# A change to a kernel

A Trainium2 kernel in raw Bass. Each change is traced through the code before it is run; then its result is given, and at the end why.

## The inputs

From the reference program:

~~~python
kernel_name = 'mk_sandwich_d1_jaxref_r4_667b44'
~~~

The reference program's inputs, by name, type and shape:

~~~text
L0_attn_x: float32 [2, 2048, 256]
L0_attn_Wq: float32 [1024, 256]
L0_attn_Wk: float32 [1024, 256]
L0_attn_Wv: float32 [1024, 256]
L0_attn_Wa: float32 [1024, 256]
L0_attn_ba: float32 [1024]
L0_attn_Wb: float32 [16, 256]
L0_attn_bb: float32 [16]
L0_attn_Wg: float32 [16, 256]
L0_attn_bg: float32 [16]
L0_attn_WaR: float32 [1024, 256]
L0_attn_baR: float32 [1024]
L0_attn_Wo: float32 [256, 1024]
L0_attn_ln_w: float32 [256]
L0_attn_ln_b: float32 [256]
L0_ffn_router_w: float32 [64, 256]
L0_ffn_e_bias: float32 [64]
L0_ffn_Wg: float32 [64, 256, 128]
L0_ffn_Wu: float32 [64, 256, 128]
L0_ffn_Wd: float32 [64, 128, 256]
L0_ffn_SWg: float32 [256, 256]
L0_ffn_SWu: float32 [256, 256]
L0_ffn_SWd: float32 [256, 256]
~~~

## The kernel

This version passes the check below. Parts that the changes do not touch are left out, as marked.

~~~python
import collections
from contextlib import ExitStack
import concourse.bass as bass
from concourse import mybir
ALU = mybir.AluOpType
ACT = mybir.ActivationFunctionType
F32 = mybir.dt.float32
AX_X = mybir.AxisListType.X
P = 128
C = 64
NB = 6
NW = 2
Q = 32
EPS = 1e-5
K_TINY = 1e-24
STREAMS = [(0, 0), (0, 1), (1, 0), (1, 1)]
E = 64
G = 8
SCALE = 2.5
BIG = 3.0e38
TOP = 8
TILES = 320
TABLE = TILES * P + P
BLOCKS = 32
X_RING = 6
Y_RING = 3
ROW = 256 + 1
TAIL = 5600
# ... lines 29 to 35 stand in the diff
def order_of_jobs(n, chunks):
    front, route = n + 1 < chunks, n >= 1
    def two(kind):
        return [(kind, "0"), (kind, "1")]
    ends = [("A", f"{g}{h}") for g, h in STREAMS] * front
    if n < 0:
        return ends + two("V")
    jobs = [("XT", "")] * front + two("KS") + two("a") * front + two("KR") + two("r") * front + [("BG", "")] * front
    jobs += [("RT", "")] + [("PQ", str(i)) for i in range(4)] + two("k") * front + [("RL", "")] + two("RQ")
    jobs += [("KT", f"{g}{h}") for g in range(2) for h in range(2)] + two("q") * front + [("SG", "")]
    jobs += two("Z") + two("X") + two("PR") + two("U") + two("SU") + two("NS") * front + two("O") + [("SD", "")]
    jobs += two("W") + two("RU") + ends + [("RK", "")] * route + [("OUT", "")] + two("V") * front
    return jobs
class Order:
    def __init__(self, chunks):
        self.chunks = chunks
        self.engine, self.emptied, self.done, self.before = {}, {}, {}, {}
        for table, banks in ((SMALL, NB), (WIDE, NW)):
            mine = [(n, kind, kind + i) for n in range(-1, chunks) for kind, i in order_of_jobs(n, chunks) if kind in table]
            seen = collections.Counter()
            signalled = 0
            for p, (n, kind, name) in enumerate(mine):
                seen[table[kind]] += 1
                signalled += kind not in ("O", "PR")
                self.engine[n, name] = ("" if table is SMALL else "front_", table[kind])
                self.done[n, name] = (p, signalled)
                self.before[n, name] = (mine[p - banks][0], mine[p - banks][2]) if p >= banks else None
                self.emptied[n, name] = seen[table[kind]]
    def bank(self, t, n, name):
        p = self.done[n, name][0]
        return t.ps[p % NB] if self.engine[n, name][0] == "" else t.ps[NB + p % NW]
    def base(self, name, n):
        front, routed, ahead = min(n, self.chunks - 1), max(n - 1, 0), min(n, self.chunks - 2)
        return {"res_ready": ahead, "xhat_ready": ahead, "ln_var_ready": 2 * n + 2 * ahead, "plus_made": front,
                "queries_made": front, "coef_ready": 4 * front, "sel_ready": routed}[name]
def blank_before(n):
    return min(40 * n, TILES) if n < 2 else min(64 + 8 * n, TILES)
def wait_blank(eng, t, n):
    stored = sum(blank_before(m + 1) - blank_before(m) for m in range(n % 3, n + 1, 3))
    eng.wait_ge(t.sem[f"blank{n % 3}_stored"], 16 * stored)
def need(eng, t, name, value):
    if value > 0:
        eng.wait_ge(t.sem[name], value)
def wait_done(eng, t, o, n, name):
# ... lines 80 to 87 stand in the diff
    pass
def semaphores(nc, ctx, names):
    sems = {n: ctx.enter_context(nc.semaphore(n)) for n in names}
    return sems, [sems[n] for n in names]
def alloc_shared(nc, ctx):
    t = Tensors()
    def sb(name, shape, dtype=F32):
        return ctx.enter_context(nc.sbuf_tensor(name, shape, dtype))
# ... lines 96 to 102 stand in the diff
             "N_ready", "T_ready", "inv_s_ready", "inv_r_ready", "B_ready", "BR_ready", "PR_done", "O_begun", "O_done",
             "scan_done", "log_ready", "dec_ready", "plus_made", "states_ready", "pool_link", "xf_ready",
             "x2_stored", "sh_stored", "sh_ready", "sel_ready", "rec_ready",
             "late_loaded", "zeros_stored", "tiny_ready",
             "sh_sig_ready", "sh_h_ready", "tab_stored", "tab_loaded", "tab_ready", "blank0_stored", "blank1_stored", "blank2_stored",
             "w_loaded", "xT_done", "gu_done", "hT_done", "y_done", "xT_ready", "sig_ready", "h_ready", "hT_ready", "y_ready",
             "sig_link", "h_link", "y_stored0", "y_stored1", "y_stored2", "gathered0", "gathered1", "pair_added",
             "sh_loaded0", "sh_loaded1", "x2_loaded", "fin_link", "fin_var", "fin_guess", "fin_done", "out_stored0", "out_stored1"]
    names += [f"scattered{k}" for k in range(TOP)]
    names += [f"row_loaded{i}" for i in range(X_RING)]
    t.sem, t.sems = semaphores(nc, ctx, names)
    return t
def alloc_tail(nc, ctx, t):
    def sb(name, shape, dtype=F32):
        return ctx.enter_context(nc.sbuf_tensor(name, shape, dtype))
    t.tiny = sb("tiny", [P, 3])
    t.places = sb("places", [P, BLOCKS * TOP], I32)
    t.order_i, t.tab_i = sb("order_i", [P, 3], I32), sb("tab_i", [P, 3], I32)
    t.tail = sb("tail", [P, TAIL])
    take = carve(t.tail, TAIL)
    t.x_res, t.y = take(256), take(256)
    t.xrow = [take(ROW), take(ROW)]
    t.stats, t.mv, t.ln_tmp = (take(4 * n).rearrange("p (i n) -> p i n", n=n) for n in (6, 2, 2))
    t.xfs = take(2 * P).rearrange("p (k n) -> p k n", n=P)
    t.shg, t.shu, t.shd = (take(512).rearrange("p (k n) -> p k n", n=256) for i in range(3))
    t.sh_sig, t.sh_h, t.sh_y = take(2 * P), take(2 * P), take(256)
    t.upper, t.ones_sq = take(P), take(P)
    t.rw = take(2 * E).rearrange("p (k n) -> p k n", n=E)
    (t.sel, t.sel_sum, t.place, t.score, t.sfc, t.work, t.page_at, t.room, t.page_top, t.total, t.rank, t.fresh,
     t.shift, pages0, pages1) = (take(E) for i in range(15))
    t.pages = [pages0, pages1]
    t.place8 = take(TOP)
    t.e_bias, t.top = take(E), take(E).rearrange("p (g n) -> p g n", n=8)
    t.gsum, t.gtop, t.grep, t.gmask = (take(8) for i in range(4))
# ... lines 137 to 140 left out
def alloc_attention(nc, ctx, t):
# ... lines 142 to 150 left out
    t.eye = sb("eye", [P, C])
# ... lines 152 to 157 left out
    t.S, t.R = sb("S", [P, 16, C]), sb("R", [P, 16, C])
# ... lines 159 to 182 left out
    t.kT = [sb("kT_s", [P, 16, C]), sb("kT_r", [P, 16, C])]
    t.B, t.U = sb("B", [P, 16, C]), sb("U", [P, 16, C])
# ... lines 185 to 205 left out
def blk(ap):
    return ap.rearrange("p (u n) -> p u n", n=C)
# ... lines 208 to 211 left out
def route_scores(nc, t, link):
    link(nc.vector.tensor_scalar(t.score[:], t.score[:], 1.0, None, ALU.add))
    link(nc.vector.reciprocal(t.score[:], t.score[:]))
    link(nc.vector.tensor_tensor(t.sfc[:], t.score[:], t.e_bias[:], ALU.add))
# ... lines 216 to 218 left out
    link(nc.vector.tensor_tensor(t.gsum[:], t.top[:, :, 0], t.top[:, :, 1], ALU.add))
# ... lines 220 to 226 left out
def route_best(nc, t, link):
# ... lines 228 to 230 left out
    nc.vector.tensor_tensor(t.sel_sum[:], t.sel_sum[:], t.sel[:], ALU.add).then_inc(t.sem["sel_ready"], 1)
def route_weights(nc, t, link, row):
    link(nc.vector.tensor_tensor(t.work[:], t.sel[:], t.score[:], ALU.mult))
    link(nc.vector.tensor_reduce(t.wsum[:, 0:1], t.work[:], AX_X, ALU.add))
    link(nc.vector.tensor_scalar(t.wsum[:, 1:2], t.wsum[:, 0:1], 1e-20, 1.0 / SCALE, ALU.add, ALU.mult))
    link(nc.vector.reciprocal(row[:, 256:257], t.wsum[:, 1:2]))
def route_pages(nc, t, link, ps, n):
    before, after = t.pages[(n + 1) % 2], t.pages[n % 2]
    link(nc.vector.tensor_copy(t.total[:], ps[:, E:2 * E]))
    nc.vector.tensor_tensor(t.rank[:], ps[:, 0:E], t.total[:], ALU.add)
    link(nc.vector.tensor_tensor(t.fresh[:], t.total[:], t.room[:], ALU.is_gt))
    link(nc.vector.tensor_tensor_scan(after[:], t.ones_sq[:, 0:E], t.fresh[:], before[:, E - 1:E], ALU.mult, ALU.add))
# ... lines 243 to 245 left out
    nc.vector.tensor_tensor(t.rank[:], t.rank[:], t.page_at[:], ALU.add)
    link(nc.vector.tensor_tensor(t.place[:], t.place[:], t.shift[:], ALU.mult))
    nc.vector.tensor_tensor(t.shift[:], t.shift[:], t.fresh[:], ALU.mult)
    link(nc.vector.tensor_tensor(t.place[:], t.place[:], t.rank[:], ALU.add))
    nc.vector.scalar_tensor_tensor(out=t.room[:], in0=t.fresh[:], scalar=float(P), in1=t.room[:],
                                   op0=ALU.mult, op1=ALU.add)
    link(nc.vector.scalar_tensor_tensor(out=t.place[:], in0=t.place[:], scalar=1.0, in1=t.sel[:],
                                        op0=ALU.add, op1=ALU.mult))
    link(nc.vector.tensor_tensor(t.page_at[:], t.page_at[:], t.shift[:], ALU.add))
    nc.vector.scalar_tensor_tensor(out=t.page_top[:], in0=t.page_at[:], scalar=float(P), in1=t.room[:],
                                   op0=ALU.add, op1=ALU.add)
def count_pages(nc, t, n, link):
    link(nc.vector.tensor_tensor(t.page_hit[:], over(t.pages[n % 2][:], 3), bc(t.tile_of[:], E), ALU.is_le))
    return nc.vector.tensor_tensor(t.page_seen[:], t.page_seen[:], t.page_hit[:], ALU.add)
# ... lines 260 to 266 left out
def wait_scattered(eng, t, count, which=range(TOP)):
    for k in which:
        eng.wait_ge(t.sem[f"scattered{k}"], 16 * count)
# ... lines 270 to 276 left out
def shared_up(nc, t, ps):
    for w, at in ((t.shg, 0), (t.shu, 256)):
        for half in range(2):
            for kt in range(2):
                mm = nc.tensor.matmul(ps[:, at + P * half:at + P * half + P], w[:, kt, P * half:P * half + P],
                                      t.xfs[:, kt, :], start=(kt == 0), stop=(kt == 1))
    return mm
def shared_down(nc, t, ps):
    for half in range(2):
        mm = nc.tensor.matmul(ps[:, 0:256], t.sh_h[:, P * half:P * half + P], t.shd[:, half, :],
                              start=(half == 0), stop=(half == 1))
# ... lines 288 to 293 left out
def invert_steps(nc, t, link, begin, end):
    s = t.tri
    for k in range(begin, end):
        rest = Q - 1 - k
        if k == 1:
            link(nc.vector.scalar_tensor_tensor(out=s[:, 0, 2:Q], in0=s[:, 1, 2:Q], scalar=s[:, 0, 1:2], in1=s[:, 0, 2:Q],
                                                op0=ALU.mult, op1=ALU.add))
        elif k == Q - 2:
            link(nc.vector.scalar_tensor_tensor(out=s[:, 0:k, Q - 1], in0=s[:, 0:k, k], scalar=s[:, k, Q - 1:Q],
                                                in1=s[:, 0:k, Q - 1], op0=ALU.mult, op1=ALU.add))
        else:
            step = t.step[:, 0:k * rest].rearrange("p (c i) -> p c i", i=rest)
            link(nc.vector.tensor_tensor(step, s[:, 0:k, k:k + 1].broadcast_to([P, k, rest]), over(s[:, k, k + 1:Q], k), ALU.mult))
            link(nc.vector.tensor_tensor(s[:, 0:k, k + 1:Q], s[:, 0:k, k + 1:Q], step, ALU.add))
# ... lines 308 to 310 left out
        mm = nc.tensor.matmul(ps[:, 256 * m:256 * m + 256], t.ones_pair[:, :],
                              squares[:, 512 * i + 256 * m:512 * i + 256 * m + 256], start=True, stop=True)
# ... lines 313 to 330 left out
def row_coefficients(nc, t, beta):
    for g, h in STREAMS:
        half = slice(8 * h, 8 * h + 8)
        nc.gpsimd.tensor_tensor(t.L[g][:, half, :], bc(beta[:, g, half], C), over(t.neg_strict[:], 8),
                                ALU.mult).then_inc(t.sem["coef_ready"], 1)
def attention(nc, t, chunks, X, d):
    o = Order(chunks)
    with nc.Block() as block:
        half = [slice(8 * h, 8 * h + 8) for h in range(2)]
# ... lines 340 to 371 left out
        def _(pe):
# ... lines 373 to 395 left out
            def crossed(n, name, pairs):
                banks = [begin(n, f"{name}0"), begin(n, f"{name}1")]
                for ins in four(banks, odd_unit, pairs):
                    ins.then_inc(t.sem["mm_done"], 1)
# ... lines 400 to 407 left out
            def units(n, name, h, pairs):
                products(begin(n, name), h, pairs).then_inc(t.sem["mm_done"], 1)
            def of(x):
                return lambda r, u: x[r, u, :]
            def projection(n, name, w, i):
# ... lines 413 to 418 left out
                mm.then_inc(t.sem["front_mm"], 1)
            def triangles(n):
                need(pe, t, "plus_made", o.base("plus_made", n + 1))
                for g in range(2):
                    crossed(n, f"A{g}", [(of(t.kplus[g]), of(t.kminus[g]))])
            def values(n):
                for h in range(2):
# ... lines 426 to 434 left out
                    mm.then_inc(t.sem["mm_done"], 1)
            triangles(-1)
            values(-1)
            for n in range(chunks):
                front, route, ahead = flags(n)
                if front:
# ... lines 441 to 444 left out
                    mm.then_inc(t.sem["front_mm"], 1)
                need(pe, t, "states_ready", 2 * n - 1)
                crossed(n, "KS", [(of(t.kplus[0]), of(t.S))])
# ... lines 448 to 451 left out
                need(pe, t, "states_ready", 2 * n)
                crossed(n, "KR", [(of(t.kplus[1]), of(t.R))])
                if front:
# ... lines 455 to 457 left out
                    gate_matmuls(nc, t, ps).then_inc(t.sem["front_mm"], 1)
# ... lines 459 to 462 left out
                mm.then_inc(t.sem["front_mm"], 1)
                need(pe, t, "queries_made", o.base("queries_made", n))
                for i in range(4):
# ... lines 466 to 472 left out
                    mm.then_inc(t.sem["mm_done"], 1)
# ... lines 474 to 480 left out
                mm.then_inc(t.sem["front_mm"], 1)
                for h in range(2):
                    units(n, f"RQ{h}", h, [(of(t.kminus[1]), of(t.rqplus))])
                for g in range(2):
                    for h in range(2):
                        units(n, f"KT{g}{h}", h, [(of(t.kminus[g]), lambda r, u: t.eye[r, :])])
                if front:
                    for i in range(2):
                        projection(n, f"q{i}", t.wq, i)
                ps = begin(n, "SG")
                shared_up(nc, t, ps).then_inc(t.sem["front_mm"], 1)
                pe.wait_ge(t.sem["N_ready"], n + 1)
                for g in range(2):
                    ps = begin(n, f"Z{g}")
                    for u in range(16):
                        for j in range(2):
                            top, low = slice(C * j, C * j + Q), slice(C * j + Q, C * j + C)
                            mm = nc.tensor.matmul(ps[top, Q * u:Q * u + Q], t.L[g][low, u, 0:Q], t.N[low, 16 * g + u, :],
                                                  start=True, stop=True)
                    mm.then_inc(t.sem["mm_done"], 1)
                pe.wait_ge(t.sem["T_ready"], n + 1)
                for g in range(2):
                    wait_emptied(pe, t, o, n, f"Z{g}")
                    ps = begin(n, f"X{g}")
                    for u in range(16):
                        for j in range(2):
                            top = slice(C * j, C * j + Q)
                            mm = nc.tensor.matmul(ps[top, Q * u:Q * u + Q], t.T[top, 16 * g + u, :],
                                                  t.Z[top, 16 * g + u, :], start=True, stop=True)
                    mm.then_inc(t.sem["mm_done"], 1)
                PR = [begin(n, "PR0"), begin(n, "PR1")]
                four(PR, odd_unit, [(lambda r, u: t.pq[r, 0, u, :], of(t.S))], last=False, whole=True)
                pe.wait_ge(t.sem["B_ready"], n + 1)
                wait_emptied(pe, t, o, n, "X0")
                pe.wait_ge(t.sem["inv_s_ready"], n + 1)
                crossed(n, "U", [(of(t.inv[0]), of(t.B))])
                wait_emptied(pe, t, o, n, "U1")
# ... lines 518 to 524 stand in the diff
                        ps = begin(n, f"NS{i}")
                        norm_matmul(nc, t, ps, i).then_inc(t.sem["front_mm"], 1)
                O = [begin(n, "O0"), begin(n, "O1")]
                ins = four(O, pair_unit, [(of(t.S), lambda r, u: t.pq[r, 1, u, :]), (of(t.R), of(t.rqplus)),
                                          (of(t.U), lambda r, u: t.pqT[r, u, 1, :])], last=False, whole=True)
                ins[1].then_inc(t.sem["O_begun"], 1)
                ps = begin(n, "SD")
                wait_emptied(pe, t, o, n, "SG")
                shared_down(nc, t, ps).then_inc(t.sem["front_mm"], 1)
                wait_emptied(pe, t, o, n, "X1")
                pe.wait_ge(t.sem["inv_r_ready"], n + 1)
                pe.wait_ge(t.sem["BR_ready"], 2 * n + 2)
                crossed(n, "W", [(of(t.inv[1]), of(t.BR))])
                wait_emptied(pe, t, o, n, "W1")
# ... lines 539 to 545 stand in the diff
                    ps = begin(n, "RK")
                    pe.wait_ge(t.sem["sel_ready"], o.base("sel_ready", n + 1))
                    rank_matmuls(nc, t, ps).then_inc(t.sem["front_mm"], 1)
                ps = begin(n, "OUT")
                for h in range(2):
                    wait_emptied(pe, t, o, n, f"O{h}")
                for hp in range(8):
                    both = t.V[:, 2 * hp:2 * hp + 2, :].rearrange("p b n -> p (b n)")
                    mm = nc.tensor.matmul(ps[:, 0:256], both, t.wo[:, hp, :], start=(hp == 0), stop=(hp == 7))
                mm.then_inc(t.sem["mm_done"], 1)
                if front:
                    values(n)
        @block.vector
        def _(dve):
            links = [0]
            def link(ins):
                links[0] += 1
                ins.then_inc(t.sem["dve_link"], 1)
                dve.wait_ge(t.sem["dve_link"], links[0])
            def mm(n, name):
                wait_done(dve, t, o, n, name)
                return o.bank(t, n, name)
            def ln_stats(i, src):
                link(nc.vector.bn_stats(t.stats[:, i, :], src))
                nc.vector.bn_aggr(t.mv[:, i, :], t.stats[:, i, :]).then_inc(t.sem["ln_var_ready"], 1)
            def masked(n):
                dve.wait_ge(t.sem["coef_ready"], o.base("coef_ready", n + 1))
                for g, h in STREAMS:
                    ps = mm(n, f"A{g}{h}")
                    nc.vector.tensor_tensor(even_odd(t.L[g], h), blk(ps[:, :]), even_odd(t.L[g], h),
                                            ALU.mult).then_inc(t.sem["dve_emptied"], 1)
            def running_sum(n, gate):
                dve.wait_ge(t.sem["log_ready"], 2 * n + gate + 1)
                nc.vector.tensor_tensor_scan(t.c[:, gate, :, :].rearrange("p u n -> p (u n)"), t.restart[:],
                                             t.z[:, gate, :], 0.0, ALU.mult, ALU.add).then_inc(t.sem["scan_done"], 1)
            masked(-1)
            for n in range(chunks):
# ... lines 583 to 591 left out
                nc.vector.tensor_tensor(t.y[:], t.x_res[:], t.y[:], ALU.add).then_inc(t.sem["x2_made"], 1)
# ... lines 593 to 599 left out
                for h in range(2):
                    ps = mm(n, f"KS{h}")
                    nc.vector.tensor_tensor(even_odd(t.B, h), even_odd(t.V, h), blk(ps[:, :]),
                                            ALU.subtract).then_inc(t.sem["dve_emptied"], 1)
                wait_emptied(dve, t, o, n, "KS1")
                nc.vector.tensor_tensor(t.B[:], t.B[:], bc(t.beta[n % 2][:, 0, :], C), ALU.mult).then_inc(t.sem["B_ready"], 1)
# ... lines 606 to 610 left out
                for i in range(4):
                    ps = mm(n, f"PQ{i}")
                    nc.vector.tensor_tensor(t.pqT[:, 4 * i:4 * i + 4, :, :].rearrange("p u g n -> p u (g n)"),
                                            ps[:, :].rearrange("p (u n) -> p u n", n=2 * C),
                                            over(t.pq_mask[:].rearrange("p g n -> p (g n)"), 4),
                                            ALU.mult).then_inc(t.sem["dve_emptied"], 1)
                invert_steps(nc, t, link, 15, 20)
                for h in range(2):
                    ps = mm(n, f"RQ{h}")
                    nc.vector.tensor_tensor(t.rqT[:, half[h], :], blk(ps[:, :]), over(t.pq_mask[:, 1, :], 8),
                                            ALU.mult).then_inc(t.sem["dve_emptied"], 1)
# ... lines 622 to 624 left out
                nc.vector.transpose(t.T[:].rearrange("p n c -> p c n"), t.tri[:]).then_inc(t.sem["T_ready"], 1)
                if front:
                    wait_done(dve, t, o, n, "KT11")
                    running_sum(n, 0)
                    running_sum(n, 1)
                dve.wait_ge(t.sem["sh_sig_ready"], n + 1)
                shared_hidden_on_vector(nc, t, link, mm(n, "SG")).then_inc(t.sem["front_dve"], 1)
                if route:
                    wait_emptied(dve, t, o, n, "RL")
                    route_scores(nc, t, link)
                    route_groups(nc, t, link)
                    route_best(nc, t, link)
                for h in range(2):
                    r, rest = even_odd(t.BR, h), even_odd(t.KRt, h)
                    dve.wait_ge(t.sem["PR_done"], 2 * n + h + 1)
                    ps = o.bank(t, n, f"PR{h}")
                    nc.vector.tensor_tensor(r, even_odd(t.V, h), blk(ps[:, :]),
                                            ALU.subtract).then_inc(t.sem["dve_emptied"], 1)
                    wait_emptied(dve, t, o, n, f"PR{h}")
                    link(nc.vector.tensor_scalar(r, r, -1.0, 1.0, ALU.max, ALU.min))
                    wait_emptied(dve, t, o, n, "KR1")
                    link(nc.vector.tensor_tensor(r, r, rest, ALU.subtract))
                    nc.vector.tensor_tensor(r, r, bc(t.beta[n % 2][:, 1, h:16:2], C), ALU.mult).then_inc(t.sem["BR_ready"], 1)
                if route:
                    dve.wait_ge(t.sem["sel_ready"], o.base("sel_ready", n + 1))
                    route_weights(nc, t, link, t.xrow[n % 2])
                if front:
                    keys = t.k[:].rearrange("p u n -> p (u n)")
                    dve.wait_ge(t.sem["norm_ready"], n + 1)
                    link(nc.vector.tensor_tensor(keys, keys, t.tri[:].rearrange("p c i -> p (c i)"), ALU.mult))
                    dve.wait_ge(t.sem["dec_ready"], 2 * n + 2)
                    c2 = t.c[:].rearrange("p g u n -> p g (u n)")
                    nc.vector.tensor_tensor(c2, over(keys, 2), c2, ALU.mult)
                    nc.vector.tensor_tensor(t.kplus_both[:], over(keys, 2), t.z[:], ALU.mult).then_inc(t.sem["plus_made"], 1)
# ... lines 659 to 677 stand in the diff
                    route_pages(nc, t, link, mm(n, "RK"), n)
                    dve.sem_inc(t.sem["front_dve"], 1)
                ps = mm(n, "OUT")
                dve.wait_ge(t.sem["x2_stored"], 16 * n + 16)
                nc.vector.tensor_tensor(t.y[:], ps[:, 0:256], t.res[n % 3][:], ALU.add).then_inc(t.sem["dve_emptied"], 1)
                if route:
                    if n >= 2:
                        wait_scattered(dve, t, n - 1)
                    route_record(nc, t, link, n)
                    count_pages(nc, t, n, link)
                wait_emptied(dve, t, o, n, "OUT")
        @block.scalar
        def _(act):
            links = [0]
            def link(ins):
                links[0] += 1
                ins.then_inc(t.sem["act_link"], 1)
                act.wait_ge(t.sem["act_link"], links[0])
            def mm(n, name):
                wait_done(act, t, o, n, name)
                return o.bank(t, n, name)
            def empty(n, name, dst):
                ps = mm(n, name)
                nc.scalar.copy(dst, blk(ps[:, :])).then_inc(t.sem["act_emptied"], 1)
            def front_copy(n, name, dst):
                ps = mm(n, name)
                nc.scalar.copy(dst, blk(ps[:, :])).then_inc(t.sem["front_act"], 1)
            def layer_norm(i, order, dst, src):
                tmp = t.ln_tmp[:, i, :]
                act.wait_ge(t.sem["ln_var_ready"], order)
                nc.scalar.activation(tmp[:, 0:1], t.mv[:, i, 0:1], ACT.Copy, scale=-1.0)
                link(nc.scalar.activation(tmp[:, 1:2], t.mv[:, i, 1:2], ACT.Ln, bias=t.tiny[:, 2:3]))
                link(nc.scalar.activation(tmp[:, 1:2], tmp[:, 1:2], ACT.Exp, scale=-0.5))
                link(nc.scalar.activation(tmp[:, 0:1], tmp[:, 0:1], ACT.Copy, scale=tmp[:, 1:2]))
                return nc.scalar.activation(dst, src, ACT.Identity, bias=tmp[:, 0:1], scale=tmp[:, 1:2])
            def diagonal(n, g):
                wait_emptied(act, t, o, n, f"A{g}1")
                for q in (0, 2):
                    r = slice(Q * q, Q * q + Q)
                    ins = nc.scalar.copy(t.D[r, 16 * g:16 * g + 16, :], t.L[g][r, :, 0:Q])
                ins.then_inc(t.sem["act_diag"], 1)
            def exp_gate(n, gate):
                for i in range(2):
                    ps = mm(n, f"{'ar'[gate]}{i}")
                    for m in range(4):
                        hp = 4 * i + m
                        ins = nc.scalar.activation(t.z[:, gate, P * hp:P * hp + P], ps[:, P * m:P * m + P], ACT.Exp,
                                                   bias=t.neg_bias[:, gate, hp:hp + 1], scale=-1.0)
                    ins.then_inc(t.sem["front_act"], 1)
            def log_gate(n, gate):
                wait_emptied(act, t, o, n, f"{'ar'[gate]}1")
                nc.scalar.activation(t.z[:, gate, :], t.z[:, gate, :], ACT.Ln, bias=1.0).then_inc(t.sem["log_ready"], 1)
            def decays(n, gate):
                act.wait_ge(t.sem["scan_done"], 2 * n + gate + 1)
                link(nc.scalar.activation(t.dec[:, gate, :, :], t.c[:, gate, :, :], ACT.Exp, scale=-1.0))
                nc.scalar.activation(t.c[:, gate, :, :], t.c[:, gate, :, :], ACT.Exp).then_inc(t.sem["dec_ready"], 1)
            def empty_values(n):
# ... lines 735 to 746 stand in the diff
            for n in range(chunks):
                front, route, ahead = flags(n)
                norms = o.base("ln_var_ready", n)
                need(act, t, "queries_made", o.base("queries_made", n))
                layer_norm(2, norms + 1, t.y[:, :], t.y[:, :]).then_inc(t.sem["y_normed"], 1)
                if front:
                    ps = mm(n, "XT")
                    for kt in range(2):
                        ins = nc.scalar.activation(t.xnT[:, kt, :], ps[:, P * kt:P * kt + P], ACT.Identity,
                                                   bias=t.lnb[:, kt:kt + 1], scale=t.lnw[:, kt:kt + 1])
                    ins.then_inc(t.sem["front_act"], 1)
                layer_norm(3, norms + 2, t.xrow[n % 2][:, 0:256], t.y[:, :]).then_inc(t.sem["xf_ready"], 1)
                if ahead:
                    layer_norm(0, norms + 3, t.res[(n + 2) % 3][:, :], t.x_new[:, :]).then_inc(t.sem["res_ready"], 1)
                if front:
                    exp_gate(n, 0)
                for h in range(2):
                    empty(n, f"KR{h}", even_odd(t.KRt, h))
                if front:
                    exp_gate(n, 1)
                    gate_exp(nc, t, mm(n, "BG")).then_inc(t.sem["front_act"], 1)
                    wait_emptied(act, t, o, n, "BG")
                    link(nc.scalar.activation(t.bgz[:], t.bgz[:], ACT.Ln, bias=1.0))
                    nc.scalar.activation(t.beta[(n + 1) % 2][:], t.bgz[:], ACT.Exp, scale=-1.0).then_inc(t.sem["beta_ready"], 1)
                    log_gate(n, 0)
                ps = mm(n, "RT")
                nc.scalar.copy(t.xfs[:], ps[:, 0:2 * P].rearrange("p (k n) -> p k n", n=P)).then_inc(t.sem["front_act"], 1)
                if ahead:
                    layer_norm(1, norms + 4, t.xhat[:, :], t.res[(n + 2) % 3][:, :]).then_inc(t.sem["xhat_ready"], 1)
                if front:
                    front_copy(n, "k0", t.k[:, half[0], :])
                    front_copy(n, "k1", t.k[:, half[1], :])
                    log_gate(n, 1)
                ps = mm(n, "RL")
                nc.scalar.activation(t.score[:], ps[:, 0:E], ACT.Exp, scale=-1.0).then_inc(t.sem["front_act"], 1)
                for g in range(2):
                    for h in range(2):
                        empty(n, f"KT{g}{h}", t.kT[g][:, half[h], :])
                if front:
                    front_copy(n, "q0", t.q[:, half[0], :])
                    front_copy(n, "q1", t.q[:, half[1], :])
# ... lines 788 to 794 left out
                inverse_diagonal(0)
                inverse_diagonal(1)
                for g in range(2):
                    ps = mm(n, f"Z{g}")
                    for j in range(2):
                        r = slice(C * j, C * j + Q)
                        ins = nc.scalar.copy(t.Z[r, 16 * g:16 * g + 16, :], ps[r, :].rearrange("p (u n) -> p u n", n=Q))
                    ins.then_inc(t.sem["act_emptied"], 1)
                inverse_diagonal(2)
                inverse_diagonal(3).then_inc(t.sem["inv_s_ready"], 1)
                for g in range(2):
                    ps = mm(n, f"X{g}")
                    for j in range(2):
                        r = slice(C * j, C * j + Q)
                        ins = nc.scalar.copy(t.inv[g][r, :, Q:2 * Q], ps[r, :].rearrange("p (u n) -> p u n", n=Q))
                    ins.then_inc(t.sem["act_emptied"], 1)
                if front:
                    tri = t.tri[:].rearrange("p c i -> p (c i)")
                    act.wait_ge(t.sem["T_ready"], n + 1)
                    wait_emptied(act, t, o, n, "k1")
                    nc.scalar.activation(tri, t.k[:].rearrange("p u n -> p (u n)"),
                                         ACT.Square).then_inc(t.sem["keys_squared"], 1)
                for h in range(2):
                    empty(n, f"U{h}", even_odd(t.U, h))
                if front:
                    decays(n, 0)
                    decays(n, 1)
                    for i in range(2):
                        ps = mm(n, f"NS{i}")
                        nc.scalar.activation(tri[:, 512 * i:512 * i + 512], ps[:, :], ACT.Relu,
                                             bias=t.tiny[:, 0:1]).then_inc(t.sem["front_act"], 1)
                    wait_emptied(act, t, o, n, "NS1")
                    key_norms(nc, t, link, tri)
                ps = mm(n, "SD")
                need(act, t, "sh_stored", 16 * n)
# ... lines 830 to 841 stand in the diff
                decay_state(n, 1, t.R)
                if front:
                    empty_values(n)
        @block.gpsimd
        def _(pool):
            def diagonal(n):
                for g in range(2):
                    wait_emptied(pool, t, o, n, f"A{g}1")
                    for q in (1, 3):
                        r = slice(Q * q, Q * q + Q)
                        ins = nc.gpsimd.tensor_copy(t.D[r, 16 * g:16 * g + 16, :], t.L[g][r, :, Q:2 * Q])
                    ins.then_inc(t.sem["pool_diag"], 1)
                pool.wait_ge(t.sem["pool_diag"], 2 * n + 4)
            diagonal(-1)
            for n in range(chunks):
                front, route, ahead = flags(n)
                if n >= 2:
                    pool.wait_ge(t.sem["rec_ready"], n - 1)
                    for m in range(max(n - 1, 0) if n > 2 else 0, n):
                        wait_blank(pool, t, m)
                    scatter_row(nc, t, d.table, t.xrow[(n - 1) % 2], n - 1, 0)
                    scatter_row(nc, t, d.table, t.xrow[(n - 1) % 2], n - 1, 1)
                    pool.wait_ge(t.sem["x2_made"], n + 1)
                    scatter_row(nc, t, d.table, t.xrow[(n - 1) % 2], n - 1, 2)
                    pool.wait_ge(t.sem["xf_ready"], n + 1)
                    scatter_row(nc, t, d.table, t.xrow[(n - 1) % 2], n - 1, 3)
                    pool.wait_ge(t.sem["B_ready"], n + 1)
                    scatter_row(nc, t, d.table, t.xrow[(n - 1) % 2], n - 1, 4)
                    wait_scattered(pool, t, n - 1, range(5))
                pool.wait_ge(t.sem["N_ready"], n + 1)
                for q in range(4):
                    r = slice(Q * q, Q * q + Q)
                    ins = nc.gpsimd.tensor_copy(t.inv[1][r, :, Q * (q % 2):Q * (q % 2) + Q], t.N[r, 16:32, :])
                ins.then_inc(t.sem["inv_r_ready"], 1)
                pool.wait_ge(t.sem["inv_r_ready"], n + 1)
# ... lines 877 to 880 left out
                if n >= 2:
# ... lines 882 to 885 left out
                    pool.wait_ge(t.sem["O_begun"], n + 1)
# ... lines 887 to 890 left out
def first_front(nc, t, X, d, consts, late):
    with nc.Block() as block:
        half = [slice(8 * h, 8 * h + 8) for h in range(2)]
# ... lines 894 to 907 left out
        def _(pool):
# ... lines 909 to 915 left out
            nc.gpsimd.memset(t.S[:], 0.0)
# ... lines 917 to 924 left out
            nc.gpsimd.memset(t.R[:], 0.0)
# ... lines 926 to 929 left out
            pool.wait_ge(t.sem["front_act"], 2)
# ... lines 931 to 942 left out
            pool.wait_ge(t.sem["front_act"], 3)
# ... lines 944 to 946 left out
        def _(dve):
# ... lines 948 to 954 left out
            for i, (src, dst) in enumerate(((t.x_new, t.res[0]), (t.res[0], t.xhat), (t.xrow[1], t.res[1]), (t.res[1], t.xhat))):
                if i == 3:
                    dve.wait_ge(t.sem["front_mm"], 1)
# ... lines 958 to 969 left out
            for gate in range(2):
                for i in range(2):
                    dve.wait_ge(t.sem["front_mm"], 1 + 2 * gate + i + 1)
                    nc.vector.tensor_tensor(
                        t.z[:, gate, 512 * i:512 * i + 512].rearrange("p (m n) -> p m n", n=P),
                        t.ps[2 * gate + i][:, :].rearrange("p (m n) -> p m n", n=P),
                        bc(t.gate_bias[:, gate, 4 * i:4 * i + 4], P), ALU.add).then_inc(t.sem["front_dve"], 1)
            dve.wait_ge(t.sem["restart_ready"], 1)
            for gate in range(2):
                dve.wait_ge(t.sem["log_ready"], gate + 1)
                nc.vector.tensor_tensor_scan(t.c[:, gate, :, :].rearrange("p u n -> p (u n)"), t.restart[:],
                                             t.z[:, gate, :], 0.0, ALU.mult, ALU.add).then_inc(t.sem["scan_done"], 1)
            dve.wait_ge(t.sem["front_mm"], 10)
            dve.wait_ge(t.sem["bg_exp_ready"], 1)
            link(nc.vector.tensor_scalar(t.beta[0][:], t.bgz[:], 1.0, None, ALU.add))
# ... lines 985 to 991 left out
        def _(pe):
# ... lines 993 to 996 left out
            mm.then_inc(t.sem["front_mm"], 1)
            pe.wait_ge(t.sem["front_act"], 1)
            for f, w in enumerate((t.wa, t.war, t.wk)):
                for i in range(2):
# ... lines 1001 to 1005 left out
                    mm.then_inc(t.sem["front_mm"], 1)
            for i in range(2):
# ... lines 1008 to 1012 left out
                mm.then_inc(t.sem["front_mm"], 1)
            pe.wait_ge(t.sem["late_loaded"], 16 * len(late))
            pe.wait_ge(t.sem["front_dve"], 4)
            gate_matmuls(nc, t, t.ps[2]).then_inc(t.sem["front_mm"], 1)
            pe.wait_ge(t.sem["keys_squared"], 1)
            for i in range(2):
                norm_matmul(nc, t, t.ps[i], i).then_inc(t.sem["front_mm"], 1)
        @block.scalar
        def _(act):
# ... lines 1022 to 1036 left out
            act.wait_ge(t.sem["front_mm"], 1)
# ... lines 1038 to 1040 left out
            ins.then_inc(t.sem["front_act"], 1)
            ln_guess(3)
            for gate in range(2):
                act.wait_ge(t.sem["front_dve"], 2 * gate + 2)
                link(nc.scalar.activation(t.z[:, gate, :], t.z[:, gate, :], ACT.Exp, scale=-1.0))
                nc.scalar.activation(t.z[:, gate, :], t.z[:, gate, :], ACT.Ln, bias=1.0).then_inc(t.sem["log_ready"], 1)
            for h in range(2):
                act.wait_ge(t.sem["front_mm"], 5 + h + 1)
                ins = nc.scalar.copy(t.k[:, half[h], :], blk(t.ps[4 + h][:, :]))
            ins.then_inc(t.sem["front_act"], 1)
            for h in range(2):
                act.wait_ge(t.sem["front_mm"], 7 + h + 1)
                ins = nc.scalar.copy(t.q[:, half[h], :], blk(t.ps[6 + h][:, :]))
            ins.then_inc(t.sem["front_act"], 1)
# ... lines 1055 to 1058 left out
            act.wait_ge(t.sem["front_mm"], 10)
# ... lines 1060 to 1062 left out
            for i in range(2):
                act.wait_ge(t.sem["front_mm"], 11 + i)
# ... lines 1065 to 1067 left out
def last_tile(nc, t, d, chunks):
    before, row = t.xrow[(chunks - 1) % 2], t.xrow[chunks % 2]
    with nc.Block() as block:
# ... lines 1071 to 1075 left out
        def _(dve):
# ... lines 1077 to 1088 left out
            nc.vector.tensor_tensor(t.y[:], t.x_res[:], t.y[:], ALU.add).then_inc(t.sem["x2_made"], 1)
            dve.wait_ge(t.sem["x2_made"], 1)
            layernorm(3, 2, row[:, 0:256], t.y[:, :]).then_inc(t.sem["xf_ready"], 1)
            dve.wait_ge(t.sem["front_act"], 2)
# ... lines 1093 to 1097 left out
            dve.wait_ge(t.sem["front_mm"], 4)
# ... lines 1099 to 1102 left out
            link(nc.vector.tensor_reduce(t.page_order[:], t.page_seen[:], AX_X, ALU.add))
# ... lines 1104 to 1108 left out
        def _(act):
# ... lines 1110 to 1122 left out
            act.wait_ge(t.sem["front_mm"], 1)
            nc.scalar.copy(t.xfs[:], t.ps[0][:, 0:2 * P].rearrange("p (k n) -> p k n", n=P)).then_inc(
                t.sem["front_act"], 1)
            act.wait_ge(t.sem["front_mm"], 2)
            nc.scalar.activation(t.score[:], t.ps[1][:, 0:E], ACT.Exp, scale=-1.0).then_inc(t.sem["front_act"], 1)
            act.wait_ge(t.sem["front_mm"], 3)
# ... lines 1129 to 1133 left out
            act.wait_ge(t.sem["front_mm"], 5)
# ... lines 1135 to 1142 left out
        def _(pe):
# ... lines 1144 to 1146 left out
            mm.then_inc(t.sem["front_mm"], 1)
            pe.wait_ge(t.sem["front_act"], 1)
            for kt in range(2):
                mm = nc.tensor.matmul(t.ps[1][:, 0:E], t.xfs[:, kt, :], t.rw[:, kt, :], start=(kt == 0), stop=(kt == 1))
            mm.then_inc(t.sem["front_mm"], 1)
            shared_up(nc, t, t.ps[3]).then_inc(t.sem["front_mm"], 1)
            pe.wait_ge(t.sem["sel_ready"], 1)
            rank_matmuls(nc, t, t.ps[2]).then_inc(t.sem["front_mm"], 1)
            pe.wait_ge(t.sem["sh_h_ready"], 1)
            shared_down(nc, t, t.ps[5]).then_inc(t.sem["front_mm"], 1)
# ... lines 1157 to 1165 left out
def experts(nc, t, d, out):
# ... lines 1167 to 1173 left out
    with nc.Block() as block:
# ... lines 1175 to 1306 left out
        def _(dve):
# ... lines 1308 to 1328 left out
            def add_pair(b, p):
# ... lines 1330 to 1332 left out
                link(nc.vector.tensor_tensor(term, term, other, ALU.add))
                if p == 0:
                    dve.wait_ge(t.sem[f"sh_loaded{b % 2}"], 16 * (b // 2 + 1))
                nc.vector.tensor_tensor(total, total, term, ALU.add).then_inc(t.sem["pair_added"], 1)
# ... lines 1337 to 1340 left out
            def output(b):
# ... lines 1342 to 1346 left out
                nc.vector.tensor_tensor(total, total, t.x2_row, ALU.add).then_inc(t.sem["fin_done"], 1)
# ... lines 1348 to 1375 left out
def program(nc, a, out):
# ... lines 1377 to 1386 left out
    with ExitStack() as whole:
        t = alloc_shared(nc, whole)
        alloc_tail(nc, whole, t)
        with ExitStack() as ctx:
# ... lines 1391 to 1394 left out
            late = [(t.wv[:], a["wv"]), (t.wo[:], a["wo"]), (t.wbg[:], a["wbg"]),
                    (t.eye[:], a["eye"]), (t.neg_strict[:], a["neg_strict"]), (t.ones_pair[:], a["ones_pair"]),
# ... lines 1397 to 1408 left out
def layouts(np, d):
# ... lines 1410 to 1445 left out
    a["ident"] = np.eye(P, dtype=np.float32)
    a["eye"] = two(r == c)
    a["neg_strict"] = -two(r > c)
    a["ones_pair"] = np.kron(np.eye(2), np.ones((C, C))).astype(np.float32)
# ... lines 1450 to 1465 left out
~~~

## The check

Each version is built for the chip and then run in the instruction-level simulator with its race detector on. The run must end, and the outputs must be finite and agree with the reference within bounds. A version can fail by a data race, a semaphore race, a deadlock, NaN or inf, wrong values, a read of memory that it has not written, or a refusal by the build. The simulator fills memory that was never written with NaN and refuses most reads of bytes that still belong to an earlier tile.

## Change 1, to the kernel above

~~~diff
--- before.py
+++ after.py
@@ -29,7 +29,7 @@
 PACK = 2 * 257 + 256
 I32 = mybir.dt.int32
 SMALL = {"V": "act", "KT": "act", "A": "dve", "PQ": "dve", "RQ": "dve", "Z": "act", "X": "act",
-         "KS": "dve", "KR": "act", "U": "act", "PR": "dve", "W": "act", "O": "out", "SU": "dve", "RU": "dve",
+         "KS": "dve", "KR": "act", "U": "act", "PR": "dve", "W": "act", "O": "out", "SU": "state", "RU": "state",
          "OUT": "dve"}
 WIDE = {"XT": "act", "a": "act", "r": "act", "BG": "act", "RT": "act", "k": "act", "RL": "act", "q": "act",
         "SG": "dve", "NS": "act", "SD": "act", "RK": "dve"}
@@ -80,8 +80,8 @@
     eng.wait_ge(t.sem["front_mm" if o.engine[n, name][0] else "mm_done"], o.done[n, name][1])
 def wait_emptied(eng, t, o, n, name):
     front, engine = o.engine[n, name]
-    if engine == "out":
-        eng.wait_ge(t.sem["out_emptied"], o.emptied[n, name])
+    if engine in ("out", "state"):
+        eng.wait_ge(t.sem[engine + "_emptied"], o.emptied[n, name])
     else:
         eng.wait_ge(t.sem["front_" + engine if front else engine + "_emptied"], o.emptied[n, name])
 class Tensors:
@@ -96,7 +96,7 @@
     t.ident = sb("ident", [P, P])
     t.ps = [ctx.enter_context(nc.psum_tensor(f"bank{i}", [P, 512], F32)) for i in range(8)]
     names = ["consts_loaded", "x_loaded", "x_res_loaded",
-             "mm_done", "front_mm", "dve_emptied", "act_emptied", "out_emptied", "front_dve", "front_act",
+             "mm_done", "front_mm", "dve_emptied", "act_emptied", "out_emptied", "state_emptied", "front_dve", "front_act",
              "dve_link", "act_link", "ln_var_ready", "ln_guess_ready", "xhat_ready", "x2_made", "y_normed", "res_ready",
              "keys_squared", "norm_ready", "bg_exp_ready", "beta_ready", "key_ready",
              "coef_ready", "act_diag", "pool_diag", "restart_ready", "queries_made",
@@ -518,7 +518,7 @@
                 for ins in four(PR, odd_unit, [(lambda r, u: t.pqT[r, u, 0, :], of(t.U))], first=False, whole=True):
                     ins.then_inc(t.sem["PR_done"], 1)
                 for h in range(2):
-                    units(n, f"SU{h}", h, [(of(t.kT[0]), of(t.U))])
+                    units(n, f"SU{h}", h, [(of(t.kT[0]), of(t.U)), (lambda r, u: t.eye[r, :], of(t.S))])
                 if front:
                     pe.wait_ge(t.sem["keys_squared"], n + 1)
                     for i in range(2):
@@ -539,7 +539,7 @@
                 for ins in four(O, pair_unit, [(of(t.B), of(t.rqT))], first=False, whole=True):
                     ins.then_inc(t.sem["O_done"], 1)
                 for h in range(2):
-                    units(n, f"RU{h}", h, [(of(t.kT[1]), of(t.B))])
+                    units(n, f"RU{h}", h, [(of(t.kT[1]), of(t.B)), (lambda r, u: t.eye[r, :], of(t.R))])
                 if front:
                     triangles(n)
                 if route:
@@ -659,19 +659,11 @@
                     nc.vector.tensor_tensor(t.pq[:, 0, :, 1:C], t.k[:, :, 1:C], t.dec[:, 0, :, 0:C - 1], ALU.mult)
                     nc.vector.tensor_copy(t.pq[:, 0, :, 0:1], t.k[:, :, 0:1])
                 dve.wait_ge(t.sem["O_begun"], n + 1)
-                for h in range(2):
-                    ps = mm(n, f"SU{h}")
-                    nc.vector.tensor_tensor(t.S[:, half[h], :], blk(ps[:, :]), t.S[:, half[h], :],
-                                            ALU.add).then_inc(t.sem["dve_emptied"], 1)
                 if front:
                     wait_emptied(dve, t, o, n, "q1")
                     nc.vector.tensor_tensor(t.pq[:, 1, :, :], t.q[:], t.dec[:, 0, :, :], ALU.mult)
                     nc.vector.tensor_tensor(t.rqplus[:], t.q[:], t.dec[:, 1, :, :], ALU.mult)
                     nc.vector.tensor_copy(t.dec_end[(n + 1) % 2][:], t.dec[:, :, :, C - 1]).then_inc(t.sem["queries_made"], 1)
-                for h in range(2):
-                    ps = mm(n, f"RU{h}")
-                    nc.vector.tensor_tensor(t.R[:, half[h], :], blk(ps[:, :]), t.R[:, half[h], :],
-                                            ALU.add).then_inc(t.sem["dve_emptied"], 1)
                 if front:
                     masked(n)
                 if route:
@@ -735,12 +727,15 @@
                 for h in range(2):
                     empty(n, f"V{h}", t.V[:, half[h], :])
             def decay_state(n, g, state):
+                act.wait_ge(t.sem["O_begun"], n + 1)
                 for h in range(2):
-                    wait_emptied(act, t, o, n, f"{'SR'[g]}U{h}")
+                    ps = mm(n, f"{'SR'[g]}U{h}")
                     for u in range(8 * h, 8 * h + 8):
-                        ins = nc.scalar.activation(state[:, u, :], state[:, u, :], ACT.Copy,
+                        ins = nc.scalar.activation(state[:, u, :], ps[:, C * (u % 8):C * (u % 8) + C], ACT.Copy,
                                                    scale=t.dec_end[n % 2][:, g, u:u + 1])
-                ins.then_inc(t.sem["states_ready"], 1)
+                    ins.then_inc(t.sem["state_emptied"], 1)
+                wait_emptied(act, t, o, n, f"{'SR'[g]}U1")
+                act.sem_inc(t.sem["states_ready"], 1)
             empty_values(-1)
             diagonal(-1, 0)
             diagonal(-1, 1)
@@ -830,12 +825,12 @@
                 nc.scalar.copy(t.sh_y[:], ps[:, 0:256]).then_inc(t.sem["front_act"], 1)
                 wait_emptied(act, t, o, n, "SD")
                 act.sem_inc(t.sem["sh_ready"], 1)
+                decay_state(n, 0, t.S)
                 for h in range(2):
                     empty(n, f"W{h}", even_odd(t.B, h))
                 for h in range(2):
                     act.wait_ge(t.sem["O_done"], 2 * n + h + 1)
                     nc.scalar.copy(by_pair(t.V[:], h), o.bank(t, n, f"O{h}")[:, :].rearrange("p (a b n) -> p a b n", b=2, n=C)).then_inc(t.sem["out_emptied"], 1)
-                decay_state(n, 0, t.S)
                 if front:
                     diagonal(n, 0)
                     diagonal(n, 1)
~~~

### Trace

1. Inventory.
- Tables: `SU` and `RU` move from "dve" to "state".
- `wait_emptied`: "out" and "state" both select `engine + "_emptied"`.
- Names: the semaphore `state_emptied` is added.
- PE, SU: a second pair `(eye[r, :], S)` is added.
- PE, RU: a second pair `(eye[r, :], R)` is added.
- Vector: the four adds into S and R, with their waits for SU and RU, are removed.
- Scalar, `decay_state`: waits for `O_begun`, reads the SU/RU bank, writes S/R scaled by `dec_end`, increments `state_emptied` per h, then `sem_inc` on `states_ready`.
- Scalar order: `decay_state(n, 0, t.S)` moves from after the O copies to before the W copies.

2. Bank order. The small jobs of a front chunk run X0 X1 PR0 PR1 U0 U1 SU0 SU1 O0 O1 W0 W1 RU0 RU1 A00 A01 A10 A11 OUT V0 V1. With NB = 6, `before` gives SU0←X0, O0←PR0, W0←U0, RU0←SU0, RU1←SU1, A00←O0, A10←W0, OUT←RU0, V0←RU1. The table change alters no position, so `bank` and `done` stay; `signalled` excludes only O and PR. Only the `emptied` counts move.

3. Counts of `state_emptied`. Chunk -1 has no SU or RU. Chunk 0 expects SU0=1, SU1=2, RU0=3, RU1=4; chunk 1 expects 5 to 8; the last chunk expects up to 4·chunks. Scalar runs `decay_state(n, 0, ...)` and then `decay_state(n, 1, ...)`, two increments each: 1, 2, 3, 4. They match. `dve_emptied` loses four increments per chunk and four entries per chunk in `seen`, so KS, PQ, RQ, PR, A and OUT remain consistent through `o.emptied`. A is incremented four times in `masked`, OUT once.

4. `states_ready`. PE waits 2n-1 before KS and 2n before KR. Each `decay_state` adds one: after S of chunk n it is 2n+1, after R it is 2n+2. For n=1, KS needs 1 and KR needs 2. The increment is now a sequencer one, and the PSUM page of the Trainium skill warns that such an increment does not mark completion. Here `wait_emptied(act, t, o, n, f"{'SR'[g]}U1")` stands before it, and that count comes from the last activation itself. ScalarE is strict FIFO, so the warning is met.

5. Does Scalar overwrite S while PE still reads it? Readers in chunk n are KS, PR (first part), SU0/SU1 (new) and the first part of O. `act.wait_ge(t.sem["O_begun"], n + 1)` follows `ins[1].then_inc(t.sem["O_begun"], 1)`, which PE issues after all of those; matmuls complete in program order. `mm(n, "SU0")` also waits the bank itself. For R the readers are KR, O's first part and RU; `mm(n, "RU0")` covers half 0, and RU1 reads only units 8 to 15, while half 1 is written only after `mm(n, "RU1")`. No overlap is left.

6. Does PE read S before it is written? The new S read in SU comes after KS, which waited 2n-1; the R read in RU comes after KR, which waited 2n. In chunk 0 both tensors are the `nc.gpsimd.memset` zeros from the earlier block. `eye` is in `late`, and PE waits `late_loaded` in `first_front`; KT already reads `t.eye[r, :]`.

7. Is the product right? `matmul` gives lhsT.T @ rhs. `a["eye"] = two(r == c)` stacks a 64×64 identity on each partition half, so the pair gives S itself, shape 64×64, on the same row half as kT and U. Both new operands are fp32 in SBUF with the same start partition. The bank then holds SU + S. The old code added and afterwards scaled by `dec_end[n % 2]`; the new activation computes the same product from PSUM.

8. Accumulation with two pairs. `first_mm` clears the bits of the whole bank on the written quadrants. If `products` loops pairs inside each unit, with start only on the first, each unit closes before the next start and the sum holds. Pairs outside with a start per unit would still be right, as pair 1 without start would only find cleared bits: that would overwrite and lose data. The last sentence needs correcting: that order would be wrong. The body of `products` is in lines left out (400 to 407). It takes a list of pairs, while `four` has `first`, `last` and `whole` for groups split across calls, which suggests that plain `products` closes each unit. The printed lines show no fault.

9. Column layout. The old add used `blk(ps[:, :])` against `S[:, half[h], :]`, so unit u sits at columns 64·(u%8). The new read `ps[:, C * (u % 8):C * (u % 8) + C]` gives 0:64 for u=8 and 448:512 for u=15. ScalarE may read PSUM, and a `[P, 1]` scale was already used here.

10. Cycles. Scalar reaches `decay_state(n, 0, ...)` after the SD copy. PE issues O's first part before SD, so `O_begun` and SU are met without W. RU0 needs SU0 emptied, which Scalar does before the W copies; PE issues W without needing SU emptied, since W0←U0. Then O's end, RU0 and RU1 run, and A00←O0 needs the Scalar copy that follows `O_done`. Vector runs `masked(n)` on A, the Scalar diagonals follow, then `decay_state(n, 1, ...)` empties RU0 and RU1. OUT←RU0 and V0←RU1 wait for that. Nothing before it on Scalar or Vector waits for OUT: Vector's RK and OUT come after `masked`. In the last chunk there are no A jobs, and OUT←O0. Had S's decay kept its old place, RU0 would still have followed O's copies; no circle exists in the new order either.

11. Waits lost on Vector. It no longer waits for SU before writing `pq[:, 1]`, `rqplus` and `dec_end[(n + 1) % 2]`, nor for RU before `masked(n)`. PE's readers of `pq[:, 1]` and `rqplus` are O's first part, closed by the `O_begun` wait that stays; O's second part reads B and `rqT`. `dec_end[(n + 1) % 2]` was last read by the R decay of chunk n-1, and `O_begun` of n comes after KR's wait for `states_ready` 2n. `masked(n)` waits for A, later in `mm_done` than RU. Next chunk's KS write to B waits for KS in `mm_done`, after RU's read of B.

12. `dec_end[n % 2]` on Scalar: `need(act, t, "queries_made", o.base("queries_made", n))` at the chunk's start asks for n, so the value from chunk n-1 is there. Vector writes the other slot meanwhile.

13. PSUM collisions: Scalar reads SU or RU banks only after `mm_done`, and PE returns to a bank through the emptied wait of the job six before. The body of `begin` is left out, but it is used this way for every job. Vector no longer touches these banks.

14. Weighing. Counts, order, values and hazards agree in the printed lines. The riskiest access is Scalar's earlier write of S beside PE's new read; `act.wait_ge(t.sem["O_begun"], n + 1)` closes it. The remaining doubt is how the unseen `products` sets start flags for two pairs. The forecast is a pass.

Verdict before the run: it passes the check (chance of passing: 84 in 100).

### Result

The version passed the check. It also gave the right result on a Trainium2 chip.

## Why change 1 passed

A near version deadlocked:

~~~text
DeadlockException: Deadlock detected!
simulate(): machine quiescent with 50 timeline(s) still parked — deadlock:
  core 0 I-1847: parked on SemWait { wait: SyncWait { sync_type: semaphore, id: 106, ant_name: Some("act_emptied"), wait_mode: sem_ge_imm, wait_value: Some(18), wait_reg: None }, receive_overhead_ns: 29 }
  core 0 I-32112: parked on SemWait { wait: SyncWait { sync_type: semaphore, id: 103, ant_name: Some("mm_done"), wait_mode: sem_ge_imm, wait_value: Some(33), wait_reg: None }, receive_overhead_ns: 7 }
[cut]
~~~

From that version to this one (the hunks that bear on the fault; one other is left out):

~~~diff
--- before.py
+++ after.py
@@ -30,5 +30,5 @@
 I32 = mybir.dt.int32
 SMALL = {"V": "act", "KT": "act", "A": "dve", "PQ": "dve", "RQ": "dve", "Z": "act", "X": "act",
-         "KS": "dve", "KR": "act", "U": "act", "PR": "dve", "W": "act", "O": "out", "SU": "act", "RU": "act",
+         "KS": "dve", "KR": "act", "U": "act", "PR": "dve", "W": "act", "O": "out", "SU": "state", "RU": "state",
          "OUT": "dve"}
 WIDE = {"XT": "act", "a": "act", "r": "act", "BG": "act", "RT": "act", "k": "act", "RL": "act", "q": "act",
@@ -81,6 +81,6 @@
 def wait_emptied(eng, t, o, n, name):
     front, engine = o.engine[n, name]
-    if engine == "out":
-        eng.wait_ge(t.sem["out_emptied"], o.emptied[n, name])
+    if engine in ("out", "state"):
+        eng.wait_ge(t.sem[engine + "_emptied"], o.emptied[n, name])
     else:
         eng.wait_ge(t.sem["front_" + engine if front else engine + "_emptied"], o.emptied[n, name])
@@ -734,5 +734,5 @@
                         ins = nc.scalar.activation(state[:, u, :], ps[:, C * (u % 8):C * (u % 8) + C], ACT.Copy,
                                                    scale=t.dec_end[n % 2][:, g, u:u + 1])
-                    ins.then_inc(t.sem["act_emptied"], 1)
+                    ins.then_inc(t.sem["state_emptied"], 1)
                 wait_emptied(act, t, o, n, f"{'SR'[g]}U1")
                 act.sem_inc(t.sem["states_ready"], 1)
@@ -826,4 +826,5 @@
                 wait_emptied(act, t, o, n, "SD")
                 act.sem_inc(t.sem["sh_ready"], 1)
+                decay_state(n, 0, t.S)
                 for h in range(2):
                     empty(n, f"W{h}", even_odd(t.B, h))
@@ -831,5 +832,4 @@
                     act.wait_ge(t.sem["O_done"], 2 * n + h + 1)
                     nc.scalar.copy(by_pair(t.V[:], h), o.bank(t, n, f"O{h}")[:, :].rearrange("p (a b n) -> p a b n", b=2, n=C)).then_inc(t.sem["out_emptied"], 1)
-                decay_state(n, 0, t.S)
                 if front:
                     diagonal(n, 0)
~~~

The place that could most easily break is the emptied count. `wait_emptied` compares a counter with the job order of `order_of_jobs`, so Scalar must empty the jobs of one counter in that order.

In the near version SU and RU counted in `act_emptied`. Chunk 0 then expects: V of -1 to 2, KR 4, KT 8, Z 10, X 12, U 14, SU 16, W 18. Scalar emptied W before SU, so it stopped at 14 + 2 = 16. PE waits for 18 (`wait_emptied(pe, t, o, n, "W1")`) before the last part of O. Scalar waits for `O_done` before its O copies, and its `decay_state(n, 0, t.S)` stood after them. That is a circle. The message's `act_emptied` 18 fits this wait; `mm_done` 33 is A00 of chunk 0, likely Vector in `masked`. The message names neither job.

Here `ins.then_inc(t.sem["state_emptied"], 1)` leaves W at 16, and within `state_emptied` SU gives 1, 2 and RU 3, 4 in job order. The S decay also now runs before the W copies. By this count either edit alone would break the circle; neither was run alone. The rule comes from the code. The chip run passed too.

The trace in hindsight. The forecast was right. Steps 3 and 10 decided it: the `state_emptied` counts and the cycle walk. Step 3 never counted `act_emptied`, the counter on which the near version stuck, so the worth of a separate semaphore went unnamed.

Step 11, "PE's readers of `pq[:, 1]` and `rqplus` are O's first part": RQ also reads `t.rqplus` and PQ also reads `pq[:, 1]`; PE issues both earlier, so `O_begun` covers them.

Step 13, "Vector no longer touches these banks": OUT takes RU0's bank in a front chunk, as step 2 says, and Vector reads it; the emptied waits order this.

Step 8 corrected its own start-flag sentence and rested on the unseen `products`; the pass settles that the two-pair sums come out right. Step 13 also rested on the unseen `begin`.

To carry over. When a job moves to another engine's cumulative emptied counter, recount that counter in the order in which the engine really empties, against the order that the table assumes, and look for a wait inside that stretch which depends on the peer.
